# A change to a kernel

A Trainium2 kernel in raw Bass. Each change is traced through the code before it is run; then its result is given, and at the end why.

## The inputs

The reference program's inputs, by name, type and shape:

~~~text
x: float32 [16, 128, 256]
ctx_512: float32 [16, 128, 128]
itok_BxS2xS_0_7: int32 [16, 128, 128]
L0_attn_W_Q: float32 [16, 256, 64]
L0_attn_b_Q: float32 [16, 64]
L0_attn_W_K: float32 [16, 256, 64]
L0_attn_b_K: float32 [16, 64]
L0_attn_W_V: float32 [16, 256, 64]
L0_attn_b_V: float32 [16, 64]
L0_attn_W_O: float32 [16, 64, 256]
L0_attn_b_O: float32 [256]
L0_xattn_proj_in: float32 [8, 512, 256]
L0_xattn_proj_out: float32 [8, 256, 512]
L0_ffn_router_w: float32 [256, 16]
L0_ffn_wg_r: float32 [16, 256, 64]
L0_ffn_wu_r: float32 [16, 256, 64]
L0_ffn_wd_r: float32 [16, 64, 256]
L0_ffn_wg_s: float32 [2, 256, 128]
L0_ffn_wu_s: float32 [2, 256, 128]
L0_ffn_wd_s: float32 [2, 128, 256]
L1_attn_Wqkv: float32 [256, 768]
L1_attn_Wproj: float32 [256, 256]
L1_attn_bproj: float32 [256]
L1_xattn_Wq: float32 [256, 256]
L1_xattn_bq: float32 [256]
L1_xattn_Wk: float32 [128, 256]
L1_xattn_bk: float32 [256]
L1_xattn_Wv: float32 [128, 256]
L1_xattn_bv: float32 [256]
L1_xattn_Wo: float32 [256, 256]
L1_xattn_bo: float32 [256]
L1_ffn_gate_w: float32 [8, 256]
L1_ffn_gate_b: float32 [8]
L1_ffn_rms_w: float32 [8]
L1_ffn_w1: float32 [8, 256, 512]
L1_ffn_b1: float32 [8, 512]
L1_ffn_w2: float32 [8, 512, 256]
L1_ffn_b2: float32 [8, 256]
~~~

## The kernel

This version passes the check below. Parts that the changes do not touch are left out, as marked.

~~~python
import math
import concourse.bass as bass
from concourse import mybir
DT = mybir.dt
F32, F32R, BF16, I32 = DT.float32, DT.float32r, DT.bfloat16, DT.int32
ACT = mybir.ActivationFunctionType
ALU = mybir.AluOpType
AX = mybir.AxisListType
P = 128
B, S, D = 16, 128, 256
DC = D // P
GB = 4
# ... lines 13 to 20 left out
FC = (SH_HID + R_N * R_MID) // P
# ... lines 22 to 29 left out
class Region:
    def __init__(self, nc, start, size):
        self.nc, self.start, self.at, self.end = nc, start, start, start + size
    def place(self, name, shape, dt):
# ... lines 34 to 37 left out
        t = self.nc.alloc_sbuf_tensor_at(name, shape, dt, offset=self.at)
        self.at += size
        assert self.at <= self.end, (name, self.at - self.start)
# ... lines 41 to 46 left out
    both = [w[:, i, :, :].rearrange("p t n -> p (t n)") for i in range(DC)]
# ... lines 48 to 57 left out
def program(nc, x_in, ctxT_in, itokT_in, w_a1, w_e1i, w_e1o, w_ffn, w_a4, w_a5, w_e6i, w_e6o,
# ... lines 59 to 93 left out
    ps = nc.alloc_psum_tensor("ps", [P, 8, GT], F32)
# ... lines 95 to 102 left out
    a5_at = r1c.at
# ... lines 104 to 109 left out
    n_km_at = n_end.at
# ... lines 111 to 153 left out
    def view(w, at, k, n):
        return [t[:, at:at + k * n].rearrange("p (k n) -> p k n", k=k) for t in w]
# ... lines 156 to 163 left out
    GW, WT, NGW, NP = 2, 2 * S, B // 2, 2 * B
# ... lines 165 to 167 left out
    def w_slot(G):
        W.QT[G] = m.place(f"wQT{G}", [P, 8, WT], F32)
        at = m.at
        W.KT[G] = m.place(f"wKT{G}", [P, 8, WT], F32)
        return at
# ... lines 173 to 176 left out
    m.at += 8 * KB
# ... lines 178 to 197 left out
        G, k = divmod(p, 4)
# ... lines 199 to 210 left out
    w_place = {f: F for F, f in enumerate(w_start() + [f for p in range(NP) for at in w_of_step(p) for f in at])}
    def w_fill(G, kind, j=0):
        return w_place[kind, (G, j)]
    def w_pairs(*at):
        return [(kind, i) for kind, i in at if 0 <= i < NP]
# ... lines 216 to 252 left out
    def w_tensor(pe, after):
# ... lines 254 to 258 left out
        def transposed_x(G):
            pe.wait_ge(x_loaded[G // 2], 16)
            bank = g_fill(w_fill(G, "x"))
            for ch in range(DC):
                for j in range(GW):
                    at = (ch * GW + j) * S
                    last = nc.tensor.transpose(bank[:, at:at + S], X[:, GW * G + j, ch * P:(ch + 1) * P], ident[:, :])
# ... lines 266 to 553 left out
    def mix_setup(tag, gelu, win, wout, first, pair0, per):
# ... lines 555 to 560 left out
        m.at = n_km_at if gelu else m2_hidden_at
# ... lines 562 to 572 left out
        else:
            c.slots = [pair(m, f"{tag}w{i}", [P, 2 * RAW]) for i in range(2)]
            c.slot0 = [Region(nc, r1.start + at * KB, 8 * KB).place(f"{tag}w{at}", [P, 2 * RAW], F32R) for at in (8, 40)]
        c.end, c.n = m.at, [0]
# ... lines 577 to 605 left out
    def cut(w, at, n):
        return [t[:, at:at + n] for t in w]
# ... lines 608 to 641 left out
    def mix_tensor_parts(pe, c):
        def transposed_x(k):
# ... lines 644 to 648 left out
            if c.gelu and k == 0:
                pe.wait_ge(N.s["g_evac"], n_filled(NGG - 1, NF - 1))
# ... lines 651 to 802 left out
    def gate_scale(v, c, at, part):
# ... lines 804 to 807 left out
        half = at // 2 if part == 2 and at >= 2 else at
        own = slice(at * GB, (at + 1) * GB) if part == 2 and at >= 2 else slice(at * 8, at * 8 + 8)
# ... lines 810 to 829 left out
        else:
            v.wait_ge(c.s["ex_ready"], at if at >= 2 else 1)
# ... lines 832 to 1008 left out
    assert m.at <= n_at
# ... lines 1010 to 1013 left out
        order = [("l", 0), ("e", 0)]
# ... lines 1015 to 1100 left out
    def ffn_tensor(pe, first_keys, first_queries):
# ... lines 1102 to 1105 left out
        def up(g, c):
            pe.wait_ge(s["sg_ready"], g * FC + c + 1)
            pe.wait_ge(s["t_done"], g * FC + c + 1)
            for part in range(2):
                at = (part * FC + c) * P
                for k in range(DC):
                    last = split3(nc, ps[:, 2 * part + c % 2, :], wgu[0][:, k, at:at + P], wgu[1][:, k, at:at + P],
# ... lines 1113 to 1216 left out
    def ffn_vector(v, link, of_mixture, following):
# ... lines 1218 to 1285 left out
        def steps(g, order):
            if type(g) is not int:
                link.begin(g, 1, F_LINKS)
            for kind, c in order:
# ... lines 1290 to 1294 left out
                    n_lo_qk(v, 0, kind[1], c)
                elif kind == "l":
                    logits(g)
                    if type(g) is int and g == 0:
                        of_mixture[0](0)
                elif kind == "a":
                    residual(g - 1)
                elif kind == "r":
                    router(g)
                elif kind == "t":
                    product(g, c)
                    if type(g) is int and g == 0 and 3 <= c < 6:
                        of_mixture[c - 2]()
                        if c == 5:
                            v.sem_inc(stage_done, 1)
                    if type(g) is int and g == 0 and 6 <= c < 10:
                        k = c - 6
                        n, at = (768, k * 768) if k < 2 else (256, 1536 + (k - 2) * 256)
                        split_unit(v, U_A4, k, cut(wA4, at, n), n, quarter=(D, k + 1) if k < 2 else None, whole=None if k < 2 else wo4[:, (k - 2) * D:(k - 1) * D])
                elif kind == "c":
                    gates_transposed(g)
                    if type(g) is int and g == 0:
                        of_mixture[0](1, 2, 3)
                elif kind == "h":
                    v.wait_ge(s["hi_ready"], g * FC + c + 1)
                    nc.vector.tensor_tensor(F3.hT[1][:, c % 3, :], F3.h32[:, c % 2, :], F3.hT[0][:, c % 3, :].bitcast(F32),
                                            ALU.subtract).then_inc(s["h_ready"], 1)
                elif kind == "m":
                    norm_stats(g - 1)
                elif kind == "n":
                    norm(g - 1)
            if type(g) is not int:
                link.end(NG - 1)
        ffn_groups(v, steps)
        def last_residual(j):
            if j == 0:
                v.wait_ge(s["d_full"], NG)
            residual_of(NG - 1, j)
            if j == GB - 1:
                v.wait_ge(s["r_done"], NG * GB + C1)
                v.sem_inc(stage_done, 1)
        return last_residual, lambda: norm_stats(NG - 1), lambda: norm(NG - 1)
    NGG = 2 * NG
    NQUADS, NSEQS = NGG * NQ, NGG * GB
    NF, NK, NQF, NV = DC + 2 * DC + GB, DC, 2 * DC, 3 * DC
    ROWS = 6 * HD
    LAID = 6 * 16
    N = Stage()
    m = r2.again()
    nQc_h = m.place("nQc_h", [P, DC, GT], F32R)
    N.XT = F3.XT
    m.at += 2 * DC * GT * 4
    N.Qc = nQc_h, m.place("nQc_l", [P, DC, GT], F32R)
    N.Kc = pair(m, "nKc", [P, DC, GT])
    N.CT = pair(m, "nCT", [P, GT])
    N.ctxg = m.place("nctxg", [P, GT], F32)
    m.at = r2.start + 32 * KB
    N.r = m.place("nr", [P, 2, D], F32)
    N.z = m.place("nz", [P, 2, D], F32)
    N.zT = m.place("nzT", [P, 2, DC, S], F32)
    N.rec = m.place("nrec", [P, H], F32)
    N.zr = m.place("nzr", [P, 4, S], F32)
    N.PT = m.place("nPT", [P, 2, QH, S], F32)
    N.XT0 = pair(Region(nc, m.at, 8 * KB), "nXT0", [P, DC, GT])
    N.Kc0 = pair(Region(nc, keep.start + B * D * 4, 8 * KB), "nKc0", [P, DC, GT])
    f_last = Region(nc, r1.start + 8 * FU * 4, 4 * KB).place("f3last", [P, GB, D], F32)
    N.Pr = m.place("nPr", [P, 4, QH, S], F32)
    assert m.at <= n_at
    N.V, N.Km, N.Qs, N.XB = n_V, n_Km, n_Qs, n_XB
    N.s = signals("n", "g_full g_evac xt_hi qk_hi ct_hi ct_ready ctx_loaded s_full s_max p_ready pt_full pt_even pt_odd z_full "
                       "z_zeroed zr_ready zb_full rec_done z_ready zt_full zt_ready eps_added o_full r_done xb_ready ln_var rstd_ready x_done")
    N.q_laid = [sem(f"n_q_laid{j}") for j in range(2)]
    N.k_laid = [sem(f"n_k_laid{j}") for j in range(2)]
    def pt_ready(n):
        return N.s["pt_odd" if n % 2 else "pt_even"], n // 2 + 1
    SB = (0, 1)
    TB, ZB5, EB = (2, 7), 3, 6
    ZROWS = 32
    def n_of(G):
        return (A4, A5)[G // NG]
# ... lines 1375 to 1382 stand in the diff
        return [n_fills(G + 1)[k]] if G + 1 < NGG and k in n_fills(G + 1) else []
    def n_quad(kind, n, lag=0):
        return [(kind, n - lag)] if 0 <= n - lag < NQUADS else []
    def n_seq(kind, n, lag):
        return [(kind, (n - lag) // 4)] if (n - lag) % 4 == 0 and 0 <= (n - lag) // 4 < NSEQS else []
    N_STEPS = NQUADS + 17
# ... lines 1389 to 1396 stand in the diff
        for n in range(N_STEPS):
            later = n_following(n, 1)
            order += n_quad("t", n, 2) + (later if n == NQUADS - 1 else []) + n_quad("s", n)
            order += ([("me", 0)] if n == NQUADS - NQ + M_E_AT else []) + (later if n >= NQUADS else [])
            order += n_seq("ze", n, 5) + n_seq("zt", n, 8) + n_fill_of(n) + (later if n < NQUADS - 1 else [])
        return order
    def n_order_vector():
        order = list(n_fills(0).values())
        for n in range(N_STEPS):
            later = n_following(n - 1, 1)
            shared = [f for f in later if f[0] in ("mx", "ml")]
            back = n_seq("zn", n, 8) + n_quad("t", n, 2)
            order += n_quad("s", n) + (shared + back if n == NQUADS else back + shared)
            order += [("mv", 0)] if n == NQUADS - NQ + M_BIAS_AT else []
            order += n_seq("nb", n, 16) + n_seq("ns", n, 14) + n_seq("na", n, 11)
            order += n_fill_of(n - 1) + [f for f in later if f not in shared] + ([("fs", 0)] if n == 3 else []) + ([("fn", 0)] if n == 6 else [])
        return order
    def n_order_pool():
        order = []
        for n in range(N_STEPS):
            order += n_quad("s", n) + n_seq("na", n, 11) + n_seq("ns", n, 14)
            order += [("mg", 0)] if n == NQUADS - NQ + M_G_AT[0] + 1 else []
        return order
    M_X_AT, M_L_AT, M_U_AT, M_D_AT = (2, 4, 7, 9, 15, 16), (6, 11, 17), (16, 17, 18, 19), (20, 21)
    M_B_AT, M_G_AT, M_E_AT, M_BIAS_AT = (13,), (13, 15, 17), 17, 2
    def n_following(n, later=0):
        k = n - (NQUADS - NQ)
        order = [("m" + kind, at.index(k)) for kind, at in (("b", M_B_AT), ("x", M_X_AT), ("l", M_L_AT), ("d", M_D_AT), ("g", M_G_AT)) if k in at]
        blocks = [("mu", M_U_AT.index(k - later))] if k - later in M_U_AT else []
        return blocks + order if k == NQ else order + blocks
    n_ring = [f for f in n_order() if f[0] in ("x", "k", "q", "v") or f[0] == "zb" and f[1] < NSEQS - GB - 1]
    n_place = {f: F for F, f in enumerate(n_ring)}
    def n_bank(f):
        if f[0] == "q" and f[1][0] == 0:
            return ps[:, (FC % 2) + 2 * f[1][1], :]
        return ps[:, G0 + (n_place[f] % 2 if f in n_place else 0), :]
    def n_taken(f):
        kind, i = f
        if kind == "zb":
            return N.s["z_ready"], i + 1
        return N.s["g_evac"], n_filled(i[0], {"x": 0, "k": NK, "q": NQF, "v": NV}[kind] + i[1])
    def n_x(G):
        return N.XT0 if G == 0 else N.XT
    def n_keys(G):
        return N.Kc0 if G == 0 else N.Kc
    def n_lay_queries(queue, j, *only):
        for x in only or range(2):
            for t in range(3):
                own = slice(HD * (3 * x + t), HD * (3 * x + t + 1))
                seqs, tok = slice(2 * j, 2 * j + 2), slice(2 * j * S, (2 * j + 2) * S)
                queue.dma_start(N.Qs[own, :, seqs, :].rearrange("e p b s -> e p (b s)").bitcast(F32),
                                N.Qc[t % 2][:, x, tok].bitcast(F32)).then_inc(N.q_laid[j], 16)
    def n_sync(sp, beside):
        s = N.s
        def lay(to, j, own, c, x, done):
            seqs, tok = slice(2 * j, 2 * j + 2), slice(2 * j * S, (2 * j + 2) * S)
            sp.dma_start(to[own, :, seqs, :].rearrange("e p b s -> e p (b s)").bitcast(F32),
                         c[:, x, tok].bitcast(F32)).then_inc(done[j], 16)
        def lay_keys(G, j, *only):
            for x in only or range(2):
                for t in range(3):
                    own = slice(HD * (3 * x + t), HD * (3 * x + t + 1))
                    lay(N.Km[:, :, x, :, :], j, own, n_keys(G)[t // 2], x, N.k_laid)
        def lay_queries(j, *only):
            n_lay_queries(sp, j, *only)
        for G in range(NGG):
            if G == 0:
                for x in range(2):
                    sp.wait_ge(s["g_evac"], n_filled(G, NK + x))
                    sp.sem_inc(waited_sp, 1)
                    lay_keys(0, 0, x)
                sp.wait_ge(s["g_evac"], n_filled(G, NQF))
                sp.sem_inc(waited_sp, 1)
                lay_queries(0, 0)
                lay_keys(0, 1)
                sp.wait_ge(s["g_evac"], n_filled(G, NQF + 1))
                sp.sem_inc(waited_sp, 1)
                lay_queries(1)
            else:
                sp.wait_ge(s["g_evac"], n_filled(G, NK + 1))
# ... lines 1477 to 1487 left out
            if G >= NG - 1 and G + 2 < NGG:
# ... lines 1489 to 1491 left out
    def n_pool(pool, beside):
# ... lines 1493 to 1515 left out
        for kind, i in n_order_pool():
# ... lines 1517 to 1529 left out
            elif kind == "s" and i % NQ == 0:
                G = i // NQ
                if NG - 1 <= G < NGG - 1:
# ... lines 1533 to 1561 left out
    def n_tensor(pe, after, projections):
# ... lines 1563 to 1625 left out
        def back_z(B):
            pe.wait_ge(s["zr_ready"], B + 1)
            if ("zb", B) in n_place:
                bank = g_fill("zb", B)
            else:
                pe.wait_ge(s["g_evac"], n_filled(NGG - 1, NF - 1))
                pe.wait_ge(s["z_ready"], B)
                bank = n_bank(("zb", B))
# ... lines 1634 to 1652 left out
        for kind, i in n_order():
# ... lines 1654 to 1671 left out
            elif kind == "pv":
                values(i)
            elif kind == "zb":
                back_z(i)
            elif kind == "zt":
# ... lines 1677 to 1702 left out
    def n_scalar(act, after):
# ... lines 1704 to 1712 left out
        for kind, i in n_order_scalar():
# ... lines 1714 to 1731 left out
            elif kind == "mx":
                if i == DC:
                    for j in range(2):
                        act.wait_ge(N.k_laid[j], NGG * LAID)
                        act.sem_inc(waited_act, 1)
                        act.wait_ge(N.q_laid[j], NGG * LAID)
# ... lines 1738 to 1747 left out
            elif kind == "zt":
# ... lines 1749 to 1769 left out
    def n_vector(v, link, of_ffn, c6, after):
# ... lines 1771 to 1781 left out
        def normalised(B):
            zz = n_bank(("zb", B)).rearrange("p (h e) -> p h e", h=H)
# ... lines 1784 to 1866 left out
    with block as block:
        @block.sync
        def _(sp):
# ... lines 1870 to 1895 left out
            for k in range(4):
                n, at = (768, k * 768) if k < 2 else (256, 1536 + (k - 2) * 256)
                load_unit(sp, U_A4, k, w_a4[:, at:at + n], n)
# ... lines 1899 to 2093 left out
~~~

## The check

Each version is built for the chip and then run in the instruction-level simulator with its race detector on. The run must end, and the outputs must be finite and agree with the reference within bounds. A version can fail by a data race, a semaphore race, a deadlock, NaN or inf, wrong values, a read of memory that it has not written, or a refusal by the build. The simulator fills memory that was never written with NaN and refuses most reads of bytes that still belong to an earlier tile. The race detector takes semaphore waits and drains, with what follows from them, as order. Queue order serves between TensorE's matmuls and transposes, except in the row-tile case below; on another engine it does not order a compute instruction's write after an earlier compute instruction's read, whatever the distance. It also counts as data races, when nothing orders them, two engines on one PSUM bank and 32-partition quadrant, reads included; two matmuls from different row tiles of one tiling mode into one bank and quadrant; and two Pool instructions in which different Q7 cores both read or both write the same 16 partitions, the cores being counted from each operand's start partition. A wait on an engine's compute instruction covers its earlier compute instructions. Most reads of SBUF or PSUM bytes last written under another tensor's name are refused, padding included.

## Change 1, to the kernel above

~~~diff
--- before.py
+++ after.py
@@ -1375,8 +1375,8 @@
     def n_filled(G, f):
         return G * NF + f + 1
     def n_fills(G):
-        at = {0: ("x", 0), 2: ("x", 1), 4: ("k", 0), 5: ("k", 1), 6: ("q", 0), 8: ("q", 1),
-              9: ("v", 0), 10: ("v", 1), 12: ("v", 2), 14: ("v", 3)}
+        at = {0: ("x", 0), 2: ("x", 1), 3: ("k", 0), 5: ("k", 1), 6: ("q", 0), 7: ("q", 1),
+              9: ("v", 0), 11: ("v", 1), 13: ("v", 2), 15: ("v", 3)}
         return {k: (kind, (G, j)) for k, (kind, j) in at.items()}
     def n_fill_of(n):
         G, k = divmod(n, NQ)
@@ -1389,8 +1389,9 @@
     def n_order():
         order = list(n_fills(0).values())
         for n in range(N_STEPS):
-            order += n_quad("s", n) + n_seq("zt", n, 9) + n_quad("t", n, 2) + n_quad("pv", n, 3)
-            order += n_seq("zb", n, 7) + n_seq("o", n, 10) + n_fill_of(n) + n_following(n)
+            order += n_quad("s", n)
+            order += n_quad("pv", n, 4) + n_quad("pv", n, 3) if n % 2 == 0 else []
+            order += n_quad("t", n, 2) + n_seq("zt", n, 9) + n_seq("o", n, 10) + n_seq("zb", n, 7) + n_fill_of(n) + n_following(n)
         return order
     def n_order_scalar():
         order = list(n_fills(0).values())
~~~

### Trace

1. The diff, hunk by hunk.
- Hunk 1, `n_fills`: four fills keep their steps; k0 moves 4→3, q1 8→7, v1 10→11, v2 12→13, v3 14→15. It feeds all three orders, `n_ring`, `n_place`, banks `G0`/`G0+1`, `g_full`, `g_evac`.
- Hunk 2, `n_order` (TensorE only): a step becomes s, two pv on even steps, t, zt, o, zb, fill. It touches `N.PT`, `pt_even`/`pt_odd`, banks `TB`, `ZB5`, and the ring.

2. Constants. DC=2, so NF=2+4+4=10, matching the ten entries of `n_fills`. `H` and `NQ` are left out; `n_seq` divides by 4, giving four quads a sequence and NQ=16 with GB=4. Key 15 lies inside 0..15 and is reached. The fill sequence x0,x1,k0,k1,q0,q1,v0..v3 is unchanged, so `n_filled` still numbers `g_evac` in issue order.

3. Precedence and coverage of pv. The line parses as `(pv(n-4) + pv(n-3)) if n % 2 == 0 else []`. n=0,2: none in range; n=4: pv0, pv1; n=6: pv2, pv3. Last: NQUADS is even, n=NQUADS+2 gives pv(NQUADS-2), pv(NQUADS-1), below `N_STEPS = NQUADS + 17`. Each pv is issued once, ascending.

4. Do two `N.PT` slots suffice? `N.PT` is `[P, 2, QH, S]`; `pt_ready(n)` splits by parity. TensorE runs step 4: s4, pv0, pv1, t2; step 5: s5, t3; step 6: s6, pv2, pv3, t4. t(i) still follows pv(i-2), the last reader of slot i%2, and pv(i) follows t(i). The copy of PT(i) follows t(i)'s completion, which covers earlier TensorE work. With pv placed after t in the step, this would have broken; the diff puts pv first.

5. z chain. Sequence B's last pv is 4B+3, now at step 4B+6, as before (n-3). Its first, pv(4B), moves from step 4B+3 to 4B+4. Scalar `n_seq("ze", n, 5)`: ze(B) is in step 4B+5, but ze for TensorE's z_full at 4B+6?

6. Resolving step 5. The passing code has the same relation: pv(4B+3) at step 4B+6 against ze(B) at scalar step 4B+5. Scalar step 4B+5 issues t(4B+3) before ze(B), so pv(4B+3) can run. What TensorE now does before pv(4B+3) in step 4B+6 is s and pv(4B+2), both fed by earlier scalar and vector entries. pv(4B+4) at 4B+8 finds ze(B) long issued.

7. Moved zb, o, zt. zb(B) at 4B+7, zt at 4B+9, o at 4B+10 fall on different steps, so their mutual order is unchanged. zt(B) now follows t(4B+7) in step 4B+9, relaxing TensorE. pv now precedes t in the step: pv(n-3) needs PT(n-3), copied in step n-1 of scalar and vector, ahead of their t(n-2) entry.

8. Does the ring change? zb falls on local steps 3, 7, 11, 15, before the fill.
- Old: x0(0), x1(2), zb(3), k0(4), k1(5), q0(6), zb(7), q1(8), v0, v1(10), zb(11), v2(12), v3(14), zb(15).
- New: x0, x1, zb(3), k0(3), k1, q0, zb(7), q1(7), v0(9), zb(11), v1(11), v2(13), zb(15), v3(15).
Fourteen entries a group in both; v1 and v3 swap with a zb. `n_ring` and `n_place` are computed from the new order, so banks follow it.

9. Cycle through the ring? An entry reuses the bank two places back. zb(B) at 4B+7 is taken by vector zn at 4B+8. New: zb(11) frees for v2(13); zb(15) for x0 of the next step 16, and vector step 16 begins with s, zn, t. TensorE issues s16, pv, t14, o, then x0. o(B') at step 4B'+10 is not step 16. zn needs only zb, already issued. zb(11) waits for q1... correction: two back is q1(7)→v0, v0(9)→v1(11), so zb(11) waits q1's successor order zb(7), q1, v0, zb(11): it takes q1's bank, evacuated at vector step 8. zb(15) takes v1(11)'s bank. Each taker lies earlier.

10. Overwrites of single buffers. k0 now fills at step 3 and needs x1, evacuated on scalar step 2 or vector step 3 (`n_fill_of(n - 1)`); vector step 3's earlier entries, s3 and t1, need TensorE work issued before k0. v3 for G+1 moves later, evacuated at step 15 or 16, before pv(16) at step 20. The layout of `N.V` and the waits of q1's write to `N.Qc` are left out.

11. Tail. `f[1] < NSEQS - GB - 1` excludes zb from step NQUADS-13 on; those wait `g_evac` for the last fill, v3 at step NQUADS-17, evacuated by vector at NQUADS-16. `back_z` closes that.

12. Forecast. No printed line gives a cycle or an unordered access. The riskiest new access is the write of PT(i) over a slot read by the delayed pv(i-2), closed by `order += n_quad("pv", n, 4) + n_quad("pv", n, 3)` standing before `n_quad("t", n, 2)`. A race in unseen waits remains possible; a pass is expected.

Verdict before the run: it passes the check (chance of passing: 66 in 100).

### Result

The version failed with a data race.

~~~text
PsumBankConflict: PSUM bank conflict (core 0): PE WRITE(ps) and the earlier DVE READ(ps) both use PSUM bank 5, partitions 0-31, and nothing orders them: the earlier instruction is DVE instruction #1118 and engine PE is only synchronized with DVE instructions through #1117.
Prior Instruction I-15355 : DVE TensorCopy wait:S[n_g_full]>=10 out=[dt.float32@nV_82_set+816:[[2176, 128], [17, 16], [1, 16]]] in=[dt.float32@ps_set+2560:[[4096, 128], [1, 256]]]  update:S[n_g_evac]++1
Current Instruction I-6204 :  PE Matmult wait:S[n_g_evac]>=10 out=[dt.float32@ps_set+2560:[[4096, 128], [1, 128]]] in=[dt.float32@ident_52_set:[[128, 128], [1, 128]], dt.float32@X_49_set+1152:[[4096, 128], [1, 128]]] start_tensor_calc=True stop_tensor_calc=True is_transpose=True tile_size=(128, 128) tile_position=(0, 0) 
~~~

## Trying a fix

TensorE's transpose of `X` at 1152 (sequence 4, chunk 1) is fill ("x", (1, 1)), overwriting bank 5 after `g_evac` >= 10. DVE #1118 reads that bank for v3 of group 0 (`g_full` >= 10). Both orders emit group 0's ten fills once before their loops. At n = 0, however, `n_order_vector` calls `n_fill_of(n - 1)`: `divmod(-1, 16)` gives G = -1, k = 15, and the guard has no lower bound. The change moved v3 to `15: ("v", 3)`, so ("v", (0, 3)) is evacuated twice. The first copy likely supplies count 10; the second is uncounted and unordered, and shifts `g_evac`. Key 15 was absent before. A repair must return nothing below step 0; guarding `n_fill_of` keeps the new placement. Other printed `n_fill_of` calls never go negative.

~~~diff
--- before.py
+++ after.py
@@ -1381,5 +1381,5 @@
     def n_fill_of(n):
         G, k = divmod(n, NQ)
-        return [n_fills(G + 1)[k]] if G + 1 < NGG and k in n_fills(G + 1) else []
+        return [n_fills(G + 1)[k]] if 0 <= G and G + 1 < NGG and k in n_fills(G + 1) else []
     def n_quad(kind, n, lag=0):
         return [(kind, n - lag)] if 0 <= n - lag < NQUADS else []
~~~

VectorE again evacuates each group's ten fills once, so `g_evac` matches `n_filled`, while v3 stays at local step 15. The risk is at group boundaries: x0 now takes the bank of zb rather than of v3, so its evacuation is ordered after v3's only if VectorE makes both increments. Waits in left-out lines for `N.V` and `N.Qc` may also depend on the old steps. The printed bank takers all come early enough, so a pass is more likely than not. Chance of passing: 77 in 100.

The patched version passed the check.

The run confirms the lower bound: with `0 <= G` the version passes, though it was not run on a chip. The patch cures the fault by removing the duplicate entry and its increment. It adds no order and gives up no part of the change. The forecast's sentence that x0 now takes the bank of zb rather than of v3 holds only from group 2 on: the first zb falls at step 7, so x0 of group 1 takes the bank of v2 of group 0, with the change as without it. The forecast's worries about group boundaries, `N.V` and `N.Qc` rested on left-out lines; the check reported nothing there. Hunk 2 was not tested alone.

## Why change 1 failed

Before the change these lines were protected only because `n_fills` had no key 15: the call at n=0 looked that key up and returned an empty list. The deciding rule is in the message, and the Trainium skill, "PSUM — Partial Sum Buffer", agrees: two engines on one bank and quadrant must be ordered.

A chip is exposed to the same fault (not run). The overlap can raise PSUM_COLLISION, a late copy can put transposed X into `N.V`, and the extra `g_evac` increment lets later waits pass one evacuation early.

The trace in hindsight. Step 2 says "Key 15 lies inside 0..15 and is reached" and checked only non-negative steps. It concluded that "`n_filled` still numbers `g_evac` in issue order", assuming one evacuation per fill. That is false: group 0 gets eleven entries in the vector order.

Step 10 quoted `n_fill_of(n - 1)` but ran it only at step 3 and later, so the first trip was never visited. Step 12's "No printed line gives a cycle or an unordered access" is therefore wrong in its second half.

Smaller corrections: in step 1, five fills keep their steps (x0, x1, k1, q0, v0), not four. In step 8, steps 0 to 15 add thirteen ring entries, since the first zb falls at step 7. In step 9, "q1(7)→v0" is wrong: v0 takes the bank of zb(7), and the bank of q1 goes to zb(11), as the end of that sentence says. Step 4's "this would have broken" was not run. The patched version passed with the rest of the change in place, and the trace named no second fault.

To carry over. When a schedule table gains a key near the end of its period, run every lagged caller such as `n_fill_of(n - 1)` at its first steps, n=0 included: Python's `divmod` maps -1 to the last position, and a longer lag reaches the positions before it too. A guard with no lower bound then returns an entry that, here, the list before the loop had already issued, so its semaphore increment comes twice.
